# A change to a kernel

A Trainium2 kernel in raw Bass. Each change is traced through the code before it is run; then its result is given, and at the end why.

## The inputs

From the reference program:

~~~python
kernel_name = 'mk_recurrent_d2_jaxref_r8_6eb784'
~~~

The reference program's inputs, by name, type and shape:

~~~text
L0_attn_x: float32 [4, 256, 256]
L0_attn_W_qkv: float32 [768, 256]
L0_attn_W_out: float32 [256, 256]
L0_ffn_lut: float32 [16]
L0_ffn_gate_idx: int32 [688, 256]
L0_ffn_up_idx: int32 [688, 256]
L0_ffn_down_idx: int32 [256, 688]
L1_attn_Wq: float32 [256, 256]
L1_attn_Wk: float32 [256, 256]
L1_attn_Wv: float32 [256, 256]
L1_attn_Wo: float32 [256, 256]
L1_ffn_gate_w: float32 [64, 256]
L1_ffn_w_gate: float32 [64, 176, 256]
L1_ffn_w_up: float32 [64, 176, 256]
L1_ffn_w_down: float32 [64, 256, 176]
L1_ffn_sh_gate: float32 [352, 256]
L1_ffn_sh_up: float32 [352, 256]
L1_ffn_sh_down: float32 [256, 352]
~~~

## The kernel

This version passes the check below. Parts that the changes do not touch are left out, as marked.

~~~python
from contextlib import ExitStack
import concourse.bass as bass
from concourse import mybir
P = 128
F32 = mybir.dt.float32
BF16 = mybir.dt.bfloat16
I32 = mybir.dt.int32
U32 = mybir.dt.uint32
ALU = mybir.AluOpType
ACT = mybir.ActivationFunctionType
AX = mybir.AxisListType
B, S, D = 4, 256, 256
N = B * S
NT = N // P
DC = D // P
HALF = 512
NH = N // HALF
HEAD0 = 16
OUT0_SCALE = HEAD0 ** -0.5
ATT_EPS = 1e-9
LN_EPS = 1e-5
INTER = 688
LUT = 16
FT = -(-INTER // P)
QKV_ORDER = [2, 3, 0, 1, 4, 5]
HEAD1 = 8
E = 64
TOPK = 6
CAP = 2 * (-(-N * TOPK // E))
F = 176
FS = 352
FST = -(-FS // P)
ROW = D + 2
FA = 112
FC = F - FA
REST = CAP - P
PAIRS = E // 2
UNROLL = 4
TURNS = PAIRS // UNROLL
REGION = N + 2 * P
REGIONS = 2
QUARTERS = 4
FAR = 65536.0
def fsize(t):
    return min(P, INTER - t * P)
def fssize(t):
    return min(P, FS - t * P)
def program(nc, x_d, wqkv_d, wout_d, lut_d, gidx_d, uidx_d, didx_d, wq_d, wk_d, wv_d, wo_d,
            gate_d, wgu_d, wda_d, wdc_d, shg_d, shu_d, shd_d, out_d, stage=2):
    ctx = ExitStack()
    with ctx:
        def sb(name, shape, dt=F32):
            return ctx.enter_context(nc.sbuf_tensor(name, shape, dt))
        def sem(name):
            return ctx.enter_context(nc.semaphore(name))
        ps = ctx.enter_context(nc.psum_tensor("ps", [P, 8, 512], F32))
        x_sb = sb("x_sb", [P, NT, D])
        xT = sb("xT", [P, DC, N])
        stats = sb("stats", [P, NT, 6])
        mv = sb("mv", [P, NT, 2])
        rstd = sb("rstd", [P, NT])
        R = sb("R", [P, 12900])
        gu_idx = R[:, 0:2752].bitcast(I32).rearrange("p (g c o) -> p g c o", g=2, c=DC)
        didx = R[:, 2752:4288].bitcast(I32).rearrange("p (f o) -> p f o", f=FT)
        onehot0 = R[:, 4288:4800].bitcast(BF16).rearrange("p (b n) -> p b n", b=2)
        bidx = R[:, 5312:6688].bitcast(BF16).rearrange("p (g c o) -> p g c o", g=2, c=DC)
        bdidx = R[:, 6688:7456].bitcast(BF16)
        dmask = R[:, 7456:9760].bitcast(BF16).rearrange("p (b n) -> p b n", b=3)
        dterm = R[:, 9760:9760 + 2 * FT * D].rearrange("p (b n) -> p b n", b=2)
        rows = R[:, 0:NT * TOPK * ROW].rearrange("p (t k r) -> p t k r", t=NT, k=TOPK)
        A = sb("A", [P, 8704])
        q_sb = A[:, 0:2048].rearrange("p (c n) -> p c n", c=DC)
        k_sb = A[:, 2048:4096].rearrange("p (c n) -> p c n", c=DC)
        kv_sb = A[:, 4096:6144].rearrange("p (c n) -> p c n", c=DC)
        qe_sb = A[:, 6144:8192].rearrange("p (c n) -> p c n", c=DC)
        mixed = A[:, 0:2048].rearrange("p (t d) -> p t d", t=NT)
        shared = A[:, 2048:4096].rearrange("p (t d) -> p t d", t=NT)
        scores = A[:, 4096:4608].rearrange("p (t e) -> p t e", t=NT)
        place = A[:, 4608:5120].rearrange("p (t e) -> p t e", t=NT)
        chosen = A[:, 5120:5376].bitcast(BF16).rearrange("p (t e) -> p t e", t=NT)
        onehot = A[:, 5376:6912].bitcast(BF16).rearrange("p (t k e) -> p t k e", t=NT, k=TOPK)
        picked = A[:, 6912:8448].rearrange("p (t k e) -> p t k e", t=NT // 2, k=TOPK)
        xe = A[:, 4096:4096 + 8 * ROW].rearrange("p (b e j r) -> p b e j r", b=2, e=2, j=2)
        xeT = A[:, 6160:6160 + 1536].rearrange("p (b e c n) -> p b e c n", b=2, e=2, c=DC)
        ha = A[:, 7696:7696 + 768].rearrange("p (b e n) -> p b e n", b=2, e=2)
        H = sb("H", [P, 6144])
        wqkv = H[:, 0:1536].rearrange("p (c m) -> p c m", c=DC)
        h0 = H[:, :].rearrange("p (f n) -> p f n", f=FT)
        qk = H[:, 0:4096].rearrange("p (t n) -> p t n", t=NT)
        vT = H[:, 4096:6144].rearrange("p (c n) -> p c n", c=DC)
        h1 = H[:, 0:FST * N].rearrange("p (f n) -> p f n", f=FST)
        hc = H[:, 4096:4096 + 768].rearrange("p (b e n) -> p b e n", b=2, e=2)
        W = sb("W", [P, 4288])
        wgu0 = W[:, 0:2752].rearrange("p (g c o) -> p g c o", g=2, c=DC)
        wd0 = W[:, 2752:4288].rearrange("p (f o) -> p f o", f=FT)
        wqk = W[:, 0:1024].rearrange("p (c m) -> p c m", c=DC)
        wv = W[:, 1024:1536].rearrange("p (c m) -> p c m", c=DC)
        wo = W[:, 1536:2048].rearrange("p (c m) -> p c m", c=DC)
        shg = W[:, 2048:2752].rearrange("p (c m) -> p c m", c=DC)
        shu = W[:, 2752:3456].rearrange("p (c m) -> p c m", c=DC)
        shd = W[:, 3456:4224].rearrange("p (f m) -> p f m", f=FST)
        wout = sb("wout", [P, DC, D])
        L = sb("L", [P, 4096])
        keep = L[:, 0:1024]
        silu0 = L[:, 1024:2048].rearrange("p (b n) -> p b n", b=2)
        gate0 = L[:, 2048:4096].rearrange("p (t d) -> p t d", t=NT)
        xn0 = gate0
        attn = L[:, 0:2048].rearrange("p (b c n) -> p b c n", b=B, c=DC)
        vmix = L[:, 2048:3072].rearrange("p (b c n) -> p b c n", b=2, c=DC)
        silu1 = L[:, 3072:4096].rearrange("p (b n) -> p b n", b=2)
        ye = L[:, 0:2048].rearrange("p (b e j d) -> p b e j d", b=2, e=2, j=2)
        sg = L[:, 2048:3584].rearrange("p (b e j n) -> p b e j n", b=2, e=2, j=2)
        ring = sb("ring", [P, UNROLL, 2 * DC * 2 * F + 4 * D])
        rgu = [ring[:, u, 0:2 * DC * 2 * F].rearrange("p (e c m) -> p e c m", e=2, c=DC) for u in range(UNROLL)]
        rda = [ring[:, u, 1408:1920].rearrange("p (e d) -> p e d", e=2) for u in range(UNROLL)]
        rdc = [ring[:, u, 1920:2432].rearrange("p (e d) -> p e d", e=2) for u in range(UNROLL)]
        sums = R[:, 0:REGIONS * NT * D].rearrange("p (g t d) -> p g t d", g=REGIONS, t=NT)
        zeros = sb("zeros", [P, 2 * ROW])
        gatew = sb("gatew", [P, DC, E])
        before = sb("before", [P, P], BF16)
        ones = sb("ones", [P, P], BF16)
        ie = sb("ie", [P, E])
        first_slot = sb("first_slot", [P, E])
        token = sb("token", [P, NT])
        spare = sb("spare", [P, 2, 2])
        peak = sb("peak", [P, NT])
        total = sb("total", [P, NT])
        top = sb("top", [P, NT, 8])
        top_i = sb("top_i", [P, NT, 8], U32)
        top_f = sb("top_f", [P, NT, TOPK])
        addr = sb("addr", [P, NT, TOPK])
        addr_u = sb("addr_u", [P, NT * TOPK], U32)
        amax = sb("amax", [P, B, DC])
        asum = sb("asum", [P, B, DC])
        target = sb("target", [P, UNROLL, 2, 2], U32)
        weight = sb("weight", [P, UNROLL, 2, 2])
        count = sb("count", [P, E])
        many = sb("many", [P, E])
        nth = sb("nth", [P, E])
        kinds = sb("kinds", [P, PAIRS], I32)
# ... lines 141 to 146 left out
        s_lut = sem("s_lut")
        s_gidx = [sem("s_gidx"), sem("s_uidx")]
        s_didx = sem("s_didx")
        s_pool = sem("s_pool")
# ... lines 151 to 163 left out
        s_kv = sem("s_kv")
        s_att = sem("s_att")
        s_dec = sem("s_dec")
        s_bidx = sem("s_bidx")
        s_dmask = sem("s_dmask")
        s_dterm = sem("s_dterm")
        s_dsum = sem("s_dsum")
        s_scan = sem("s_scan")
        s_prod = sem("s_prod")
        s_sg0 = sem("s_sg0")
        s_gu = sem("s_gu")
        s_sg = sem("s_sg")
        s_h = sem("s_h")
        s_d = sem("s_d")
        s_o = sem("s_o")
        s_g = sem("s_g")
        s_x1 = sem("s_x1")
        s_zero = sem("s_zero")
        s_fill = sem("s_fill")
        s_cst1 = sem("s_cst1")
        s_gatew = sem("s_gatew")
        s_w1a = sem("s_w1a")
        s_w1b = sem("s_w1b")
        s_xn1 = sem("s_xn1")
        s_rows = sem("s_rows")
        s_log = sem("s_log")
        s_sub = sem("s_sub")
        s_exp = sem("s_exp")
        s_mask = sem("s_mask")
        s_pos = sem("s_pos")
        s_addr = sem("s_addr")
        s_sizes = sem("s_sizes")
        s_scat = sem("s_scat")
        s_job = sem("s_job")
        s_fa = sem("s_fa")
        s_fd = sem("s_fd")
        s_nmax = sem("s_nmax")
        s_at = sem("s_at")
        s_gu1 = sem("s_gu1")
        s_sg1 = sem("s_sg1")
        s_h1 = sem("s_h1")
        s_we = [sem(f"s_we{u}") for u in range(UNROLL)]
        s_xe = [sem(f"s_xe{b}") for b in range(2)]
        s_te = sem("s_te")
        s_te0 = sem("s_te0")
        s_te1 = sem("s_te1")
        s_meta = sem("s_meta")
        s_gue = sem("s_gue")
        s_ue = sem("s_ue")
        s_se = sem("s_se")
        s_he = sem("s_he")
        s_de = sem("s_de")
        s_ya = sem("s_ya")
        s_base = sem("s_base")
        s_add = [sem(f"s_add{e}") for e in range(2)]
        s_more = [sem(f"s_more{e}") for e in range(2)]
        s_go = sem("s_go")
        s_added = sem("s_added")
        s_sum = [sem(f"s_sum{i}") for i in range(QUARTERS)]
        s_fin = sem("s_fin")
        s_gate1 = sem("s_gate1")
        s_mul = sem("s_mul")
        s_res = sem("s_res")
        s_res_last = sem("s_res_last")
        s_out = sem("s_out")
        x_t = x_d.rearrange("b (t p) d -> p (b t) d", p=P)
        out_t = out_d.rearrange("b (t p) d -> p (b t) d", p=P)
        CUT = [(0, 2 * P), (2 * P, 4 * P)]
        LAST = (4 * P, INTER)
        NL = 2 * DC * (INTER - 4 * P)
        TILES = [0, 1, 4, 5, 2, 3]
        GU = [(f, hf) for f in TILES for hf in range(NH)]
        def adds(n):
            return n // LUT * (LUT - 1) + n % LUT
        BETWEEN = [
            {1: (None, None), **{k: (None,) for k in range(2, 16)}},
            {k: (None,) for k in (2, 4, 7, 10, 12, 14)},
            {2: (None,), 5: (0, None), 8: (None,), 9: (1,), 12: (None,), 13: (2,), 15: (None,)},
            {2: (3, None), 5: (None,), 6: (4,), 8: (None,), 9: (5,), 11: (None,), 12: (6,), 14: (None,), 15: (7,)},
        ]
        TERMS_QKV = 16
        TERMS_BEFORE = 6
        TERMS_SILU = [1, 1, 1, 1, 2, 1, 2, 1, 0, 0, 0, 0]
        half = [slice(hf * HALF, (hf + 1) * HALF) for hf in range(NH)]
        TH = NT // NH
        JOBS = ([("qk", t) for t in range(NT)] + [("v", i) for i in range(DC * NH)] + [("score", b) for b in range(B)]
                + [("vmix", b) for b in range(B)] + [("mixed", b) for b in range(B)] + [("shared", b) for b in range(B)])
        BY_DVE = ("vmix",)
        POSITIONS_BEFORE = {("qk", 5): 0, ("score", 0): 1}
        def bank_free(eng, j):
            if j >= 4:
                by_dve = JOBS[j - 4][0] in BY_DVE
                n = sum((kind in BY_DVE) == by_dve for kind, _ in JOBS[:j - 3])
                eng.wait_ge(s_fd if by_dve else s_fa, n)
        GU1 = [(f, hf) for f in range(FST) for hf in range(NH)]
        slots = nc.dram_tensor("slots", (E * CAP, ROW), F32, kind="Internal").ap()
        sums_d = nc.dram_tensor("sums", (REGIONS * REGION, D), F32, kind="Internal").ap()
        slots_p = slots.rearrange("(q e s) r -> q e s r", e=2, s=CAP)
        sums_t = sums_d.rearrange("(g a p) d -> p g a d", p=P, g=REGIONS)
        SCAT = NT * TOPK
        block = ctx.enter_context(nc.Block())
        def turns(eng, body):
            with eng.Fori(0, TURNS - 1) as i:
                body(i * UNROLL, i, False)
            body((TURNS - 1) * UNROLL, TURNS - 1, True)
        def slots_in(e, n):
            return ps[:, e, 0:DC * CAP].rearrange("p (c n) -> p c n", c=DC)[:, :, 0:n]
        def full_of(eng, pair):
            both = eng.value_load(kinds[P - 1:P, bass.ds(pair, 1)], min_val=0, max_val=3)
            return both > 1, eng.snap(both % 2, min_val=0, max_val=1) > 0
        def full_number(eng, pair, e):
            return eng.value_load(sizes[P - 1:P, bass.ds(2 * pair + e, 1)], min_val=0, max_val=PAIRS)
        def by_size(eng, full, step):
            with eng.If(full):
                step(P, REST)
            with eng.Else():
                step(P, 0)
        def linker(eng, s):
            n = [0]
            def link(ins):
                n[0] += 1
                ins.then_inc(s, 1)
                eng.wait_ge(s, n[0])
            return link
        @block.sync
        def _(sp):
            for t in range(0, NT, 2):
                sp.dma_start(x_sb[:, t:t + 2], x_t[:, t:t + 2]).then_inc(s_xin[t // 2], 16)
            sp.dma_start(gu_idx[:, 0], gidx_d.rearrange("(c p) o -> p c o", p=P)).then_inc(s_gidx[0], 16)
            sp.dma_start(wqkv, wqkv_d.rearrange("(c p) m -> p c m", p=P)).then_inc(s_wqkv, 16)
            sp.dma_start(gu_idx[:, 1], uidx_d.rearrange("(c p) o -> p c o", p=P)).then_inc(s_gidx[1], 16)
            sp.dma_start(didx[:, 0:FT - 1],
                         didx_d[0:(FT - 1) * P].rearrange("(f p) o -> p f o", p=P)).then_inc(s_didx, 16)
            sp.wait_ge(s_pad, 1)
            sp.dma_start(didx[0:fsize(FT - 1), FT - 1], didx_d[(FT - 1) * P:INTER]).then_inc(s_didx, 16)
            sp.dma_start(wout[:], wout_d.rearrange("(c p) m -> p c m", p=P)).then_inc(s_wout, 16)
            if stage == 0:
                sp.wait_ge(s_x1, NT // 2)
                sp.dma_start(out_t, x_sb[:]).then_inc(s_out, 16)
                sp.wait_ge(s_out, 16)
                return
            sp.wait_ge(s_zero, 1)
            RP = E * CAP // P
            sp.dma_start(slots.rearrange("(p a b) r -> p a (b r)", p=P, b=2),
                         zeros[:].unsqueeze(1).broadcast_to((P, RP // 2, 2 * ROW))).then_inc(s_fill, 16)
            SR = REGIONS * REGION // P
            sp.dma_start(sums_d.rearrange("(p a b) r -> p a (b r)", p=P, b=2),
                         zeros[:, 0:2 * D].unsqueeze(1).broadcast_to((P, SR // 2, 2 * D))).then_inc(s_fill, 16)
            sp.dma_start(gatew[:], gate_d.rearrange("(c p) m -> p c m", p=P)).then_inc(s_gatew, 16)
            def load_weights(q, u):
                sp.dma_start(rgu[u], wgu_d[q]).then_inc(s_we[u], 16)
                sp.dma_start(rda[u][0:FA], wda_d[q]).then_inc(s_we[u], 16)
                sp.dma_start(rdc[u][0:FC], wdc_d[q]).then_inc(s_we[u], 16)
            def load_slots(q, b, full):
                for e in range(2):
                    def load(first, rest):
                        sp.dma_start(xe[0:first, b, e, 0], slots_p[q, e, 0:first]).then_inc(s_xe[b], 16)
                        if rest:
                            sp.dma_start(xe[0:rest, b, e, 1], slots_p[q, e, P:CAP]).then_inc(s_xe[b], 16)
                        else:
                            sp.sem_inc(s_xe[b], 16)
                    by_size(sp, full[e], load)
# ... lines 326 to 341 left out
            def body(q, turn, last):
                for u in range(UNROLL):
                    if u < UNROLL - 2 or not last:
                        sp.wait_ge(s_te, 2 * q + (2 * u + 2))
                        sp.wait_ge(s_meta, 2 * q + (2 * u + 2))
                        load_slots(q + (u + 2), u % 2, full_of(sp, q + (u + 2)))
                    if not last:
                        sp.wait_ge(s_de, 2 * q + (2 * u + 2))
                        load_weights(q + (u + UNROLL), u)
# ... lines 351 to 364 left out
        def _(pool):
# ... lines 366 to 384 left out
            for n in range(2 * LUT):
# ... lines 386 to 390 left out
                if n < LUT:
                    acc = wgu0[:, :, :, LAST[0]:LAST[1]].rearrange("p g c o -> p (g c) o")
                    term = dterm[:, n % 2, 0:NL].rearrange("p (g o) -> p g o", g=2 * DC)
                else:
                    acc, term = wd0.rearrange("p f o -> p (f o)"), dterm[:, n % 2]
                pool.tensor_tensor(acc, acc, term, ALU.add).then_inc(s_dsum, 1)
            for hf in range(NH):
                for c in range(DC):
# ... lines 399 to 406 left out
            if not stage:
                return
            pool.wait_ge(s_fill, 32)
            for t in range(NT):
# ... lines 411 to 413 left out
                for k in range(TOPK):
                    n = t * TOPK + k
                    pool.indirect_dma_start(
                        out=slots, out_offset=bass.IndirectOffsetOnAxis(ap=addr_u[:, n:n + 1], axis=0),
                        in_=rows[:, t, k], in_offset=None, bounds_check=E * CAP - 1, oob_is_err=False
                    ).then_inc(s_scat, 16)
            pool.wait_ge(s_sizes, 1)
            pool.wait_ge(s_base, 16 * B)
            def landed(e, pair, n):
                def wait(first, rest):
                    pool.wait_ge(s_add[e], 16 * n)
                    pool.sem_inc(s_go)
                    if rest:
                        pool.wait_ge(s_more[e], 16 * number)
                        pool.sem_inc(s_go)
                number = full_number(pool, pair, e)
                by_size(pool, number > 0, wait)
            def body(q, turn, last):
                for u in range(UNROLL):
                    for e in range(2):
                        def add(first, rest):
                            pool.wait_ge(s_ya, 2 * q + (2 * u + e + 3))
                            for j, m, s in ((0, first, s_add[e]), (1, rest, s_more[e])):
                                if m:
                                    pool.sem_inc(s_go)
                                    pool.indirect_dma_start(
                                        out=sums_d, in_=ye[0:m, u % 2, e, j], in_offset=None, compute_op=ALU.add,
                                        out_offset=bass.IndirectOffsetOnAxis(ap=target[0:m, u, e, j:j + 1], axis=0)
                                    ).then_inc(s, 16)
# ... lines 443 to 457 left out
        def _(act):
# ... lines 459 to 464 left out
            for g in range(2):
                act.wait_ge(s_gidx[g], 16)
                act.copy(bidx[:, g, :, LAST[0]:LAST[1]], gu_idx[:, g, :, LAST[0]:LAST[1]]).then_inc(s_bidx, 1)
            act.wait_ge(s_didx, 32)
            act.copy(bdidx, didx.rearrange("p f o -> p (f o)")).then_inc(s_bidx, 1)
            act.wait_ge(s_lut, 16)
            terms = iter(range(2 * LUT))
            def term():
# ... lines 473 to 479 left out
                if n == 0:
                    dst = wgu0[:, :, :, LAST[0]:LAST[1]].rearrange("p g c o -> p (g c) o")
                if n == LUT:
                    dst = wd0.rearrange("p f o -> p (f o)")
# ... lines 484 to 508 left out
            if not stage:
                return
            act.wait_ge(s_stat, 2)
            act.activation(rstd[:], rstd[:], ACT.Sqrt).then_inc(s_root, 1)
# ... lines 513 to 519 left out
            def take(j, out):
                act.wait_ge(s_job, j + 1)
                act.copy(out, ps[:, j % 4]).then_inc(s_fa, 1)
            def take_slots(b, n, full):
                def take(first, rest):
                    act.wait_ge(s_te, n)
                    act.copy(xeT[:, b, 0, :, 0:first + rest], slots_in(0, first + rest)).then_inc(s_te0, 1)
                by_size(act, full, take)
# ... lines 528 to 542 left out
                            m = fssize(f)
                            act.wait_ge(s_gu1, i + 1)
                            if i >= 2:
                                act.wait_ge(s_h1, i - 1)
                            act.activation(silu1[0:m, i % 2], ps[0:m, 4 + 2 * (i % 2)], ACT.Silu).then_inc(s_sg1, 1)
                elif kind in ("mixed", "shared"):
                    if (kind, n) == JOBS[-1]:
                        act.wait_ge(s_sizes, 1)
                        take_slots(0, 1, full_of(act, 0)[0])
                    out = mixed if kind == "mixed" else shared
                    take(j, out[:, 2 * n:2 * n + 2].rearrange("p t d -> p (t d)"))
                    if kind == "shared":
                        if n == 0:
                            act.wait_ge(s_fill, 32)
                        act.wait_ge(s_fa, sum(kind not in BY_DVE for kind, _ in JOBS[:j + 1]))
                        act.dma_start(sums_t[:, 0, 2 + 2 * n:4 + 2 * n], shared[:, 2 * n:2 * n + 2]).then_inc(s_base, 16)
            def body(q, turn, last):
                full = full_of(act, q)
                for u in range(UNROLL):
                    b = u % 2
                    if u < UNROLL - 1 or not last:
                        next_full = full_of(act, q + (u + 1))
                    for e in range(2):
                        def silus(first, rest):
                            n = first + rest
                            act.wait_ge(s_gue, 2 * q + (2 * u + e + 1))
                            gates = ps[0:FA, 2 + 2 * e, 0:2 * CAP].rearrange("p (j n) -> p j n", j=2)
                            act.activation(sg[0:FA, b, e, :, 0:n], gates[:, :, 0:n], ACT.Silu).then_inc(s_se, 1)
                        by_size(act, full[e], silus)
                    if u < UNROLL - 1 or not last:
                        take_slots(1 - b, 2 * q + (2 * u + 3), next_full[0])
                    for e in range(2):
                        def weigh(first, rest):
                            act.wait_ge(s_de, 2 * q + (2 * u + e + 1))
                            act.wait_ge(s_added, q + (u + 1))
                            for j, m in ((0, first), (1, rest)):
                                if m:
                                    ins = act.activation(ye[0:m, b, e, j], ps[0:m, 6 + e, j * D:(j + 1) * D], ACT.Copy,
                                                         scale=weight[0:m, u, e, j:j + 1])
                            ins.then_inc(s_ya, 1)
                        by_size(act, full[e], weigh)
                    full = next_full
            act.sem_inc(s_ya, 2)
            turns(act, body)
            for i in range(QUARTERS):
                act.wait_ge(s_fin, i + 1)
                v = sums[:, 0, 2 * i:2 * i + 2]
                act.activation(v, v, ACT.Silu).then_inc(s_gate1, 1)
        @block.tensor
        def _(pe):
            def transposes(xn, ready):
                for t in range(NT):
                    pe.wait_ge(ready, t + 1)
                    for c in range(DC):
                        mm = pe.transpose(ps[:, 2 * c + t // TH, (t % TH) * P:(t % TH + 1) * P],
                                          xn(t)[:, c * P:(c + 1) * P], ident[:])
                    mm.then_inc(s_tr, 1)
            pe.wait_ge(s_ident, 1)
            transposes(lambda t: xn0[:, t], s_xn)
            pe.wait_ge(s_wqkv, 16)
            for i in range(3 * DC * NH):
                m, hf = QKV_ORDER[i // NH], i % NH
                pe.wait_ge(s_xTa, hf + 1)
                pe.wait_ge(s_xTb, hf + 1)
                if i >= 4:
                    pe.wait_ge(s_e, i - 3)
                for c in range(DC):
                    mm = pe.matmul(ps[:, 4 + i % 4], wqkv[:, c, m * P:(m + 1) * P], xT[:, c, half[hf]],
                                   start=c == 0, stop=c == DC - 1)
                mm.then_inc(s_qkv, 1)
            for j, (f, hf) in enumerate(GU):
                m = fsize(f)
                if f * P >= LAST[0]:
                    pe.wait_ge(s_dsum, LUT - 1)
                else:
                    pe.wait_ge(s_dec, 2 * (f // 2 + 1))
                if j >= 2:
                    pe.wait_ge(s_h, j - 1)
                for g in range(2):
                    for c in range(DC):
                        mm = pe.matmul(ps[0:m, 2 * (j % 2) + g], wgu0[:, g, c, f * P:f * P + m],
                                       xT[:, c, half[hf]], start=c == 0, stop=c == DC - 1)
                mm.then_inc(s_gu, 1)
            pe.wait_ge(s_dsum, 2 * (LUT - 1))
            pe.wait_ge(s_h, len(GU))
            pe.wait_ge(s_kv, DC * NH)
            pe.wait_ge(s_wout, 16)
            for hf in range(NH):
                tiles = range(hf * TH, (hf + 1) * TH)
                for t in tiles:
                    for f in range(FT):
                        m = fsize(f)
                        mm = pe.matmul(ps[:, 4 + t // 2, t % 2 * D:(t % 2 + 1) * D], h0[0:m, f, t * P:(t + 1) * P],
                                       wd0[0:m, f], start=f == 0, stop=f == FT - 1)
                    if t % 2:
                        mm.then_inc(s_d, 1)
                pe.wait_ge(s_att, DC * (hf + 1))
                for t in tiles:
                    for c in range(DC):
                        mm = pe.matmul(ps[:, t // 2, t % 2 * D:(t % 2 + 1) * D], kv_sb[:, c, t * P:(t + 1) * P],
                                       wout[:, c], start=c == 0, stop=c == DC - 1)
                    if t % 2:
                        mm.then_inc(s_o, 1)
            if not stage:
                return
            transposes(lambda t: rows[:, t, 0], s_xn1)
            pe.wait_ge(s_gatew, 16)
            for hf in range(NH):
                pe.wait_ge(s_xTa, NH + hf + 1)
                pe.wait_ge(s_xTb, NH + hf + 1)
                for t in range(hf * TH, (hf + 1) * TH):
                    for c in range(DC):
                        mm = pe.matmul(ps[:, 4 + 2 * hf, t % TH * E:(t % TH + 1) * E], xT[:, c, t * P:(t + 1) * P],
                                       gatew[:, c], start=c == 0, stop=c == DC - 1)
                mm.then_inc(s_log, 1)
            def positions(hf):
                out = ps[:, 5 + 2 * hf, 0:TH * E]
                first, end = hf * TH, (hf + 1) * TH
                pe.wait_ge(s_mask, hf + 1)
                pe.matmul(out, before[:], chosen[:, first:end].rearrange("p t e -> p (t e)"), start=True, stop=False)
                for t in range(end - 1):
                    after = max(t + 1, first)
                    mm = pe.matmul(out[:, (after - first) * E:], ones[:],
                                   chosen[:, t:t + 1].broadcast_to((P, end - after, E)), start=False, stop=t == end - 2)
                mm.then_inc(s_pos, 1)
            pe.wait_ge(s_cst1, 1)
            pe.wait_ge(s_w1a, 16 * 5)
            def transpose_slots(b, e, uses, full):
                def transpose(first, rest):
                    for j, m in ((0, first), (1, rest)):
                        if m:
                            for c in range(DC):
                                lo = c * CAP + j * P
                                mm = pe.transpose(ps[:, e, lo:lo + m], xe[0:m, b, e, j, c * P:(c + 1) * P], ident[0:m, 0:m])
                    mm.then_inc(s_te, 1)
                if e == 0:
                    pe.wait_ge(s_xe[b], 64 * uses)
                by_size(pe, full, transpose)
            for j, (kind, n) in enumerate(JOBS):
                bank = ps[:, j % 4]
                if (kind, n) in POSITIONS_BEFORE:
                    positions(POSITIONS_BEFORE[kind, n])
                if (kind, n) == JOBS[-1]:
                    pe.wait_ge(s_fa, sum(kind not in BY_DVE for kind, _ in JOBS[:-2]))
                    pe.wait_ge(s_sizes, 1)
                    full = full_of(pe, 0)
                    for e in range(2):
                        transpose_slots(0, e, 1, full[e])
                bank_free(pe, j)
                if kind == "qk":
                    for c in range(DC):
# ... lines 694 to 741 left out
            def body(q, turn, last):
                full = full_of(pe, q)
                for u in range(UNROLL):
                    b = u % 2
                    pe.wait_ge(s_we[u], 48 * turn + 48)
                    for e in range(2):
                        def gate_up(first, rest):
                            n = first + rest
                            pe.wait_ge((s_te0, s_te1)[e], q + (u + 1))
                            for out, lo, m, s in ((ps[0:FA, 2 + 2 * e, 0:n], 0, FA, None),
                                                  (ps[:, 2 + 2 * e, CAP:CAP + n], 2 * FA, 2 * FC, s_gue),
                                                  (ps[0:FA, 3 + 2 * e, 0:n], FA, FA, s_ue)):
                                for c in range(DC):
                                    mm = pe.matmul(out, rgu[u][:, e, c, lo:lo + m], xeT[:, b, e, c, 0:n],
                                                   start=c == 0, stop=c == DC - 1)
                                if s is not None:
                                    mm.then_inc(s, 1)
                        by_size(pe, full[e], gate_up)
                    if u < UNROLL - 1 or not last:
                        next_full = full_of(pe, q + (u + 1))
                        for e in range(2):
                            transpose_slots(1 - b, e, 2 * turn + ((u + 1) // 2 + 1), next_full[e])
                    for e in range(2):
                        def down(first, rest):
                            if e == 0:
                                pe.wait_ge(s_ya, 2 * q + (2 * u + 2))
                            pe.wait_ge(s_he, 2 * q + (2 * u + e + 1))
                            for j, m in ((0, first), (1, rest)):
                                if m:
                                    out, slot = ps[0:m, 6 + e, j * D:(j + 1) * D], slice(j * P, j * P + m)
                                    pe.matmul(out, ha[0:FA, b, e, slot], rda[u][0:FA, e], start=True, stop=False)
                                    mm = pe.matmul(out, hc[0:FC, b, e, slot], rdc[u][0:FC, e], start=False, stop=True)
                            mm.then_inc(s_de, 1)
                        by_size(pe, full[e], down)
                    full = next_full
            turns(pe, body)
        @block.vector
        def _(dve):
            link = linker(dve, s_dve)
            def layernorm(layer, ready, write):
                for t in range(NT):
                    if ready is not None:
                        dve.wait_ge(ready[t // 2], 16)
                    else:
                        dve.wait_ge(s_x1, t // 2 + 1)
                    ins = dve.bn_stats(stats[:, t], x_sb[:, t])
                link(ins)
                for t in range(NT):
                    ins = dve.bn_aggr(mv[:, t], stats[:, t])
                link(ins)
                dve.tensor_scalar(rstd[:], mv[:, :, 1], LN_EPS, None, ALU.add).then_inc(s_stat, 1)
                dve.wait_ge(s_root, layer + 1)
                link(dve.reciprocal(rstd[:], rstd[:]))
                for t in range(NT):
                    write(t)
            layernorm(0, s_xin, lambda t: dve.tensor_scalar(
                xn0[:, t], x_sb[:, t], mv[:, t, 0:1], rstd[:, t:t + 1], ALU.subtract, ALU.mult).then_inc(s_xn, 1))
            for hf in range(NH):
                dve.wait_ge(s_tr, TH * (hf + 1))
                dve.tensor_copy(xT[:, 0, half[hf]], ps[:, hf]).then_inc(s_xTa, 1)
            def inner(j):
                f, hf = GU[j]
                m = fsize(f)
                dve.wait_ge(s_sg, j + 1)
                dve.tensor_tensor(h0[0:m, f, half[hf]], ps[0:m, 2 * (j % 2) + 1], silu0[0:m, j % 2],
                                  ALU.mult).then_inc(s_h, 1)
            masks = iter(range(2 * LUT))
            def term_mask():
                n = next(masks)
                if n in (0, LUT):
                    dve.wait_ge(s_bidx, 2 if n == 0 else 3)
                if n >= 3:
                    dve.wait_ge(s_dterm, n - 2)
                if n < LUT:
                    src = bidx[:, :, :, LAST[0]:LAST[1]].rearrange("p g c o -> p (g c) o")
                    dst = dmask[:, n % 3, 0:NL].rearrange("p (g o) -> p g o", g=2 * DC)
                else:
                    src, dst = bdidx, dmask[:, n % 3]
                dve.tensor_scalar(dst, src, float(n % LUT), None, ALU.is_equal).then_inc(s_dmask, 1)
            def look_up(g, cut, between):
                lo, hi = cut
                w = hi - lo
                idx = bidx[:, g, :, lo:hi]
                acc = wgu0[:, g, :, lo:hi]
                def mask(k):
                    return onehot0[:, k % 2, 0:DC * w].rearrange("p (c o) -> p c o", c=DC)
                link(dve.tensor_copy(idx, gu_idx[:, g, :, lo:hi]))
                dve.tensor_scalar(acc, idx, 0.0, lut[:, 0:1], ALU.is_equal, ALU.mult)
                link(dve.tensor_scalar(mask(1), idx, 1.0, None, ALU.is_equal))
                for k in range(1, LUT):
                    if k + 1 < LUT:
                        dve.tensor_scalar(mask(k + 1), idx, float(k + 1), None, ALU.is_equal)
                    ins = dve.scalar_tensor_tensor(acc, mask(k), lut[:, k:k + 1], acc, ALU.mult, ALU.add)
                    if k < LUT - 1:
                        link(ins)
                    else:
                        ins.then_inc(s_dec, 1)
                    for j in between.get(k, ()):
                        term_mask() if j is None else inner(j)
            dve.wait_ge(s_lut, 16)
            for n in range(4):
                dve.wait_ge(s_gidx[n % 2], 16)
                look_up(n % 2, CUT[n // 2], BETWEEN[n])
            def phi(relu, exp, c):
                link(dve.tensor_scalar(exp[:, c], exp[:, c], 1.0, -1.0, ALU.min, ALU.add))
                return dve.scalar_tensor_tensor(relu[:, c], exp[:, c], 1.0, relu[:, c], ALU.add, ALU.add)
            def times_k(c):
                for hf in range(NH):
                    i = 2 * DC * NH + c * NH + hf
                    dve.wait_ge(s_qkv, i + 1)
                    dve.tensor_tensor(kv_sb[:, c, half[hf]], ps[:, 4 + i % 4], k_sb[:, c, half[hf]],
                                      ALU.mult).then_inc(s_kv, 1)
            dve.wait_ge(s_e, 2 * DC * NH)
            dve.wait_ge(s_keep, 1)
            link(phi(k_sb, kv_sb, 0))
            times_k(0)
            link(phi(k_sb, kv_sb, 1))
            inner(8)
            times_k(1)
            for c in range(DC):
                dve.wait_ge(s_kv, (c + 1) * NH)
                dve.tensor_tensor_scan(k_sb[:, c], keep, k_sb[:, c], 0.0, ALU.mult, ALU.add)
                inner(9 + 2 * c)
                dve.tensor_tensor_scan(kv_sb[:, c], keep, kv_sb[:, c], 0.0, ALU.mult, ALU.add)
                phi(q_sb, qe_sb, c).then_inc(s_scan, 1)
                if c == 0:
                    inner(10)
            for hf in range(NH):
                for c in range(DC):
                    v, w = k_sb[:, c, half[hf]], kv_sb[:, c, half[hf]]
                    dve.wait_ge(s_prod, hf * DC + c + 1)
                    link(dve.tensor_scalar(v, v, ATT_EPS, None, ALU.add))
                    link(dve.reciprocal(v, v))
                    dve.tensor_tensor(w, w, v, ALU.mult).then_inc(s_att, 1)
            for i in range(NT // 2):
                gate = gate0[:, 2 * i:2 * i + 2].rearrange("p t d -> p (t d)")
                dve.wait_ge(s_g, i + 1)
                dve.wait_ge(s_o, i + 1)
                dve.scalar_tensor_tensor(gate, ps[:, i], OUT0_SCALE, gate, ALU.mult, ALU.mult).then_inc(s_sg0, 1)
            if not stage:
                return
            layernorm(1, None, lambda t: dve.tensor_scalar(
                rows[:, t, 0, 0:D], x_sb[:, t], mv[:, t, 0:1], rstd[:, t:t + 1],
                ALU.subtract, ALU.mult).then_inc(s_xn1, 1))
            for hf in range(NH):
                dve.wait_ge(s_tr, NT + TH * (hf + 1))
                dve.tensor_copy(xT[:, 0, half[hf]], ps[:, hf]).then_inc(s_xTa, 1)
            tiles_of = [range(hf * TH, (hf + 1) * TH) for hf in range(NH)]
            def logits_of(hf):
                return ps[:, 4 + 2 * hf, 0:TH * E].rearrange("p (t e) -> p t e", t=TH)
            def subtract_peak(hf):
                ts = slice(hf * TH, (hf + 1) * TH)
                dve.wait_ge(s_log, hf + 1)
                link(dve.tensor_reduce(peak[:, ts], logits_of(hf), AX.X, ALU.max))
                dve.tensor_tensor(scores[:, ts], logits_of(hf), peak[:, ts].unsqueeze(2).broadcast_to((P, TH, E)),
                                  ALU.subtract).then_inc(s_sub, 1)
            def choose(hf):
                ts = slice(hf * TH, (hf + 1) * TH)
                dve.wait_ge(s_exp, hf + 1)
                link(dve.tensor_reduce(total[:, ts], scores[:, ts], AX.X, ALU.add))
                link(dve.reciprocal(total[:, ts], total[:, ts]))
                link(dve.tensor_tensor(scores[:, ts], scores[:, ts], total[:, ts].unsqueeze(2).broadcast_to((P, TH, E)),
                                       ALU.mult))
                for t in tiles_of[hf]:
                    ins = dve.max(top[:, t], scores[:, t])
                link(ins)
                for t in tiles_of[hf]:
                    ins = dve.max_index(top_i[:, t], top[:, t], scores[:, t])
                link(ins)
                link(dve.tensor_copy(top_f[:, ts], top_i[:, ts, 0:TOPK]))
                link(dve.tensor_tensor(onehot[:, ts].rearrange("p t k e -> p (t k) e"),
                                       ie[:].unsqueeze(1).broadcast_to((P, TH * TOPK, E)),
                                       top_f[:, ts].rearrange("p t k -> p (t k)").unsqueeze(2)
                                       .broadcast_to((P, TH * TOPK, E)), ALU.is_equal))
                with nc.allow_low_precision(reason="0 or 1"):
                    dve.tensor_reduce(chosen[:, ts], onehot[:, ts].rearrange("p t k e -> p t e k"), AX.X,
                                      ALU.add).then_inc(s_mask, 1)
            def fill_rows(hf):
                ts = slice(hf * TH, (hf + 1) * TH)
                link(dve.tensor_reduce(total[:, ts], top[:, ts, 0:TOPK], AX.X, ALU.add))
                link(dve.tensor_scalar(total[:, ts], total[:, ts], 1e-20, None, ALU.add))
                link(dve.reciprocal(total[:, ts], total[:, ts]))
                dve.tensor_tensor(rows[:, ts, :, D + 1], top[:, ts, 0:TOPK],
                                  total[:, ts].unsqueeze(2).broadcast_to((P, TH, TOPK)), ALU.mult)
                dve.tensor_copy(rows[:, ts, :, D], token[:, ts].unsqueeze(2).broadcast_to((P, TH, TOPK)))
# ... lines 927 to 946 left out
            for hf in range(NH):
                choose(hf)
                fill_rows(hf)
                address(hf)
            link(dve.tensor_scalar(many[:], count[:], float(P), None, ALU.is_gt))
            dve.scalar_tensor_tensor(kinds[:], many[:, 0:E:2], 2.0, many[:, 1:E:2], ALU.mult, ALU.add)
            for e in range(2):
# ... lines 954 to 957 left out
            for n in range(B):
                j = first_score + n
                dve.wait_ge(s_job, j + 1)
                link(dve.tensor_reduce(amax[:, n], ps[:, j % 4].rearrange("p (c f) -> p c f", c=DC), AX.X, ALU.max))
                dve.tensor_scalar(amax[:, n], amax[:, n], -HEAD1 ** -0.5, None, ALU.mult).then_inc(s_nmax, 1)
            for n in range(B):
                dve.wait_ge(s_fa, first_score + n + 1)
                link(dve.reciprocal(asum[:, n], asum[:, n]))
                for c in range(DC):
                    ins = dve.tensor_scalar(attn[:, n, c], attn[:, n, c], asum[:, n, c:c + 1], None, ALU.mult)
                ins.then_inc(s_at, 1)
            for i, (f, hf) in enumerate(GU1):
# ... lines 970 to 980 left out
            def take_slots(u, uses, n, added, full):
                b = u % 2
                for e in (1, 0):
                    def take(first, rest):
# ... lines 985 to 988 left out
                        if e == 1:
                            dve.wait_ge(s_xe[b], 64 * uses)
                        if e == 1 and added is not None:
                            dve.wait_ge(s_added, added)
                        for j, m in ((0, first), (1, rest)):
# ... lines 994 to 998 left out
                    by_size(dve, full[e], take)
            take_slots(0, 1, 2, None, full_of(dve, 0))
            def body(q, turn, last):
                full = full_of(dve, q)
# ... lines 1003 to 1007 left out
                        def inners(first, rest):
                            n = first + rest
                            dve.wait_ge(s_se, 2 * q + (2 * u + e + 1))
                            dve.tensor_tensor(hc[0:FC, b, e, 0:n], ps[FC:2 * FC, 2 + 2 * e, CAP:CAP + n],
                                              sg[0:FC, b, e, 1, 0:n], ALU.mult)
                            dve.wait_ge(s_ue, 2 * q + (2 * u + e + 1))
                            dve.tensor_tensor(ha[0:FA, b, e, 0:n], ps[0:FA, 3 + 2 * e, 0:n], sg[0:FA, b, e, 0, 0:n],
                                              ALU.mult).then_inc(s_he, 1)
# ... lines 1016 to 1022 left out
            def finish(i):
                ts = quarter[i]
                dve.wait_ge(s_gate1, i + 1)
                dve.tensor_tensor(sums[:, 0, ts], sums[:, 0, ts], mixed[:, ts], ALU.mult).then_inc(s_mul, 1)
                if i == QUARTERS - 1:
                    dve.wait_ge(s_mul, QUARTERS)
                    dve.tensor_tensor(x_sb[:, ts], x_sb[:, ts], sums[:, 0, ts], ALU.add).then_inc(s_res_last, 1)
# ... lines 1030 to 1035 left out
def kernel(**inputs):
# ... lines 1037 to 1039 left out
    def T(name):
        return np.asarray(inputs[name]).swapaxes(-1, -2)
    PR, CH = PAIRS, DC
    wg, wu, wd = T("L1_ffn_w_gate"), T("L1_ffn_w_up"), T("L1_ffn_w_down")
# ... lines 1044 to 1056 left out
    args = [nc.dram_tensor(f"in_{n}", a.shape, mybir.dt.from_np(a.dtype), kind="ExternalInput").ap()
            for n, a in arrays.items()]
    out = nc.dram_tensor("out", (B, S, D), F32, kind="ExternalOutput").ap()
    program(nc, *args, out, stage=STAGE)
    r = run(nc, [{f"in_{n}": a for n, a in arrays.items()}], core_ids=[0])
    return r.results[0]["out"]
STAGE = 1
~~~

## The check

Each version is built for the chip and then run in the instruction-level simulator with its race detector on. The run must end, and the outputs must be finite and agree with the reference within bounds. A version can fail by a data race, a semaphore race, a deadlock, NaN or inf, wrong values, a read of memory that it has not written, or a refusal by the build. The simulator fills memory that was never written with NaN and refuses most reads of bytes that still belong to an earlier tile.

## Change 1, to the kernel above

~~~diff
--- before.py
+++ after.py
@@ -62,7 +62,7 @@
         R = sb("R", [P, 12900])
         gu_idx = R[:, 0:2752].bitcast(I32).rearrange("p (g c o) -> p g c o", g=2, c=DC)
         didx = R[:, 2752:4288].bitcast(I32).rearrange("p (f o) -> p f o", f=FT)
-        onehot0 = R[:, 4288:4800].bitcast(BF16).rearrange("p (b n) -> p b n", b=2)
+        onehot0 = R[:, 4288:5312].bitcast(BF16).rearrange("p (b n) -> p b n", b=2)
         bidx = R[:, 5312:6688].bitcast(BF16).rearrange("p (g c o) -> p g c o", g=2, c=DC)
         bdidx = R[:, 6688:7456].bitcast(BF16)
         dmask = R[:, 7456:9760].bitcast(BF16).rearrange("p (b n) -> p b n", b=3)
@@ -236,10 +236,11 @@
         def adds(n):
             return n // LUT * (LUT - 1) + n % LUT
         BETWEEN = [
-            {1: (None, None), **{k: (None,) for k in range(2, 16)}},
-            {k: (None,) for k in (2, 4, 7, 10, 12, 14)},
-            {2: (None,), 5: (0, None), 8: (None,), 9: (1,), 12: (None,), 13: (2,), 15: (None,)},
-            {2: (3, None), 5: (None,), 6: (4,), 8: (None,), 9: (5,), 11: (None,), 12: (6,), 14: (None,), 15: (7,)},
+            {1: (None, None), 2: (None,), 3: (None, None), 4: (None,), 5: (None, None), 6: (None,), 7: (None, None),
+             8: (None,), 9: (None, None), 10: (None,), 11: (None,), 12: (None,), 13: (None, None), 14: (None,),
+             15: (None, None)},
+            {1: (None,), 2: (0,), 3: (None,), 4: (1, None), 5: (2,), 6: (None,), 7: (3, None), 8: (4,), 9: (None,),
+             10: (5, None), 11: (6,), 12: (None,), 13: (7, None), 14: (None,)},
         ]
         TERMS_QKV = 16
         TERMS_BEFORE = 6
@@ -615,7 +616,7 @@
                 if f * P >= LAST[0]:
                     pe.wait_ge(s_dsum, LUT - 1)
                 else:
-                    pe.wait_ge(s_dec, 2 * (f // 2 + 1))
+                    pe.wait_ge(s_dec, f // 2 + 1)
                 if j >= 2:
                     pe.wait_ge(s_h, j - 1)
                 for g in range(2):
@@ -818,14 +819,13 @@
                 else:
                     src, dst = bdidx, dmask[:, n % 3]
                 dve.tensor_scalar(dst, src, float(n % LUT), None, ALU.is_equal).then_inc(s_dmask, 1)
-            def look_up(g, cut, between):
+            def look_up(cut, between):
                 lo, hi = cut
                 w = hi - lo
-                idx = bidx[:, g, :, lo:hi]
-                acc = wgu0[:, g, :, lo:hi]
+                idx, acc = (v[:, :, :, lo:hi].rearrange("p g c o -> p (g c) o") for v in (bidx, wgu0))
                 def mask(k):
-                    return onehot0[:, k % 2, 0:DC * w].rearrange("p (c o) -> p c o", c=DC)
-                link(dve.tensor_copy(idx, gu_idx[:, g, :, lo:hi]))
+                    return onehot0[:, k % 2, 0:2 * DC * w].rearrange("p (g o) -> p g o", g=2 * DC)
+                link(dve.tensor_copy(idx, gu_idx[:, :, :, lo:hi].rearrange("p g c o -> p (g c) o")))
                 dve.tensor_scalar(acc, idx, 0.0, lut[:, 0:1], ALU.is_equal, ALU.mult)
                 link(dve.tensor_scalar(mask(1), idx, 1.0, None, ALU.is_equal))
                 for k in range(1, LUT):
@@ -839,9 +839,10 @@
                     for j in between.get(k, ()):
                         term_mask() if j is None else inner(j)
             dve.wait_ge(s_lut, 16)
-            for n in range(4):
-                dve.wait_ge(s_gidx[n % 2], 16)
-                look_up(n % 2, CUT[n // 2], BETWEEN[n])
+            for g in range(2):
+                dve.wait_ge(s_gidx[g], 16)
+            for cut, between in zip(CUT, BETWEEN):
+                look_up(cut, between)
             def phi(relu, exp, c):
                 link(dve.tensor_scalar(exp[:, c], exp[:, c], 1.0, -1.0, ALU.min, ALU.add))
                 return dve.scalar_tensor_tensor(relu[:, c], exp[:, c], 1.0, relu[:, c], ALU.add, ALU.add)
~~~

### Trace

1. The diff, hunk by hunk.
 - `onehot0` grows from R[4288:4800] to R[4288:5312], still with b=2.
 - `BETWEEN` shrinks from four dicts to two. It places `term_mask()` (semaphore `s_dmask`, buffers `dmask`) and `inner(j)` (waits `s_sg`, increments `s_h`).
 - PE's GU wait changes from `s_dec >= 2 * (f // 2 + 1)` to `s_dec >= f // 2 + 1`.
 - `look_up` loses `g` and handles both g in one pass, over `bidx`, `wgu0` and `gu_idx`.
 - The caller waits for both `s_gidx` first, then runs two look-ups, one per cut.

2. Does the wider `onehot0` fit? R[4288:5312] is 1024 fp32 words, which is 2048 bf16 elements, or 1024 per b. A mask needs 2*DC*w = 2*2*256 = 1024, so it fills its half exactly. `bidx` starts at 5312 and `didx` ends at 4288, so no printed view alive then shares words 4800 to 5311. `rows` covers them, but its first printed DVE writes come in the second layernorm, later in the same queue and behind that layernorm's links, whose waits cover the earlier DVE work. This closes.

3. Are the new views legal? In `bidx`, `wgu0` and `gu_idx` the c stride is 688 and the g stride is 1376 = 2*688. So `(g c)` merges into four steps of 688, with 256 elements inside. The mask view is [P, 4, 256], the same shape. All operands are in SBUF and start at partition 0. The conversion from int32 to bf16 holds small indices exactly, as the values compared are 0 to 15.

4. Do the masks race with the accumulation? At trip k, `mask(k+1)` writes half (k+1)%2 while the accumulation reads half k%2. The accumulation of k-1 read the half now being overwritten, and `link(ins)` waited for it. At k=1, masks 1 and the first `acc` write precede a link on the same engine. The Trainium skill (VectorE: DVE Perf Modes) says the pipeline flush does not make a same-engine read-after-write safe. Each read of `acc` does follow a link: k=1 follows the link on `mask(1)`, k=8 the link on k=7, k=15 the link on k=14. The second look-up's first link also stands between accumulation 15 of the first and the new `mask(1)`.

5. Does the `s_dec` count match? Each look-up increments it once, at k=15, for a total of 2. The first covers columns 0:256, tiles 0 and 1, and PE waits for 1. The second covers 256:512, tiles 2 and 3, and PE waits for 2. Tiles 4 and 5 wait on `s_dsum >= 15`. No printed wait asks for 3 or 4. `s_gidx[0]` and `s_gidx[1]` are both waited for at 16 before the first copy.

6. Are there 32 term masks and eight inners? New first dict: k=1 to 15 gives 2,1,2,1,2,1,2,1,2,1,1,1,2,1,2 = 22. New second dict: None at k=1,3,4,6,7,9,10,12,13,14 = 10. The total is 32, which matches `iter(range(2 * LUT))`. Inners 0 to 7 appear in order at k=2,4,5,7,8,10,11,13, and `inner(8)` onwards follow outside. The totals agree, which leaves the interleaving open.

7. How many masks has DVE issued before each inner? The old dicts give:
 - inner 0 after 23, inner 1 after 25, inner 2 after 26, inner 3 after 27;
 - inner 4 after 29, inner 5 after 30, inner 6 after 31, inner 7 after 32.
 The new dicts give:
 - k=1 makes 23, then inner 0;
 - k=3 makes 24, then inner 1 at k=4; its None makes 25, then inner 2 at k=5;
 - k=6 makes 26, then inner 3 at k=7; its None makes 27, then inner 4 at k=8;
 - k=9 makes 28, then inner 5; the None of k=10 makes 29, then inner 6 at k=11;
 - k=12 makes 30, then inner 7 at k=13, ahead of that trip's None.

8. How many terms must ACT have run before each Silu? The ACT loop and the waits of `term` are left out. What is printed is `TERMS_QKV = 16`, `TERMS_BEFORE = 6` and `TERMS_SILU = [1, 1, 1, 1, 2, 1, 2, 1, 0, ...]`. They sum to 16+6+10 = 32, one per mask, with 22 before the Silus as the names say. Term n consumes mask n, so it needs n+1 masks.
 - If entry j runs after Silu j, Silus 0 to 7 follow 22,23,24,25,26,28,29,31 terms.
 - If entry j runs before Silu j, they follow 23,24,25,26,28,29,31,32 terms.
 The old mask counts 23,25,26,27,29,30,31,32 cover both readings.

9. Do the new counts 23,24,25,26,27,28,29,30 cover them?
 - After-reading: inners 0 to 6 are covered, with 28 against 28 at inner 5 and 29 against 29 at inner 6. Inner 7 has 30 masks, and Silu 7 stands behind 31 terms.
 - Before-reading: inner 4 already falls short, with 27 masks against 28 terms.
 Take the milder reading. DVE sits in `dve.wait_ge(s_sg, 8)` inside `inner(7)`. Mask 30 is the None that follows it at k=13, so DVE has not issued it. ACT sits in term 30 wanting `s_dmask` at 31, and Silu 7, the one that raises `s_sg` to 8, is later in the same ACT queue. The Trainium skill's PSUM page calls the ScalarE and VectorE queues strict FIFO, so neither side can pass its blocked entry.

10. Could PE or Pool free the pair? `s_dmask` is raised only by DVE in the printed code, and the eighth `s_sg` comes from ACT's Silu 7. PE's later tiles wait on `s_h` and on `s_dec >= 2`, and both sit behind the same DVE wait. No printed path opens the cycle.

11. The reverse direction: mask n waits `s_dterm >= n - 2`. Mask 21 in the first look-up needs 19 terms, and ACT runs 22 before any Silu, so that side holds.

12. Weighing: layout, masks, `s_dec` and shapes close. The mask schedule moved while the printed ACT schedule did not, and under either placement of `TERMS_SILU` entries a term needs a mask queued behind an inner that needs a later Silu. The cycle does not depend on timing, so a hang is expected at inner 7 or earlier. The left-out ACT loop is the remaining doubt.

Verdict before the run: it deadlocks (chance of passing: 14 in 100).

### Result

The version deadlocked.

~~~text
DeadlockException: Deadlock detected!
simulate(): machine quiescent with 9 timeline(s) still parked — deadlock:
  Core 0: DVE waits for ACT, ACT waits for DVE.
  The program has branches, so an instruction said to be still to come may never run.
  Core 0: DVE is stuck at I-4419 (TensorTensor, kernel.py:807): s_sg (Sem135) is 7 and must be >= 8. ACT I-1970 (Activation, kernel.py:503) would add 1, but comes 3 instructions after I-1966, where ACT is stuck; 4 more instructions would add to it.
  Core 0: ACT is stuck at I-1966 (EventSemaphore, just before kernel.py:485): s_dmask (Sem128) is 30 and must be >= 31. DVE I-4421 (TensorScalarPtr, kernel.py:821) would add 1, but comes 1 instruction after I-4419, where DVE is stuck; 1 more instruction would add to it.
  Core 0: PL is stuck at I-683 (EventSemaphore, just before kernel.py:397): s_dterm (Sem129) is 30 and must be >= 31. ACT I-1967 (Activation, kernel.py:485) would add 1, but comes 1 instruction after I-1966, where ACT is stuck; 1 more instruction would add to it.
  Core 0: SP is stuck at I-80 (DMACopy, kernel.py:330): s_gu (Sem134) is 8 and must be >= 12. PE I-2939 (Matmult, kernel.py:624) would add 1, but comes 4 instructions after I-2935, where PE is stuck; 3 more instructions would add to it.
  Core 0: PE is stuck at I-2935 (EventSemaphore, just before kernel.py:624): s_dec (Sem126) is 1 and must be >= 2. DV
~~~

## Trying a fix

Step 9, in its milder reading, found this: DVE's `inner(7)` wants `s_sg` at 8 and holds 7, while ACT's term wants `s_dmask` at 31 and holds 30. The repair must issue mask 30 first; swapping the entry at k=13 keeps every total and both merged look-ups.

~~~diff
--- before.py
+++ after.py
@@ -241,5 +241,5 @@
              15: (None, None)},
             {1: (None,), 2: (0,), 3: (None,), 4: (1, None), 5: (2,), 6: (None,), 7: (3, None), 8: (4,), 9: (None,),
-             10: (5, None), 11: (6,), 12: (None,), 13: (7, None), 14: (None,)},
+             10: (5, None), 11: (6,), 12: (None,), 13: (None, 7), 14: (None,)},
         ]
         TERMS_QKV = 16
~~~

Inner 7 now follows 31 masks, which matches the 31 terms likely ahead of Silu 7. Mask 30 needs `s_dterm` at 28, and the message shows 30 reached, so the swap closes no reverse cycle. Inners 5 and 6 keep exact counts, which the failed run passed. The total stays 32. What remains is a race or a fault later in the kernel that the deadlock hid; the earlier layout checks make that less likely. Chance of passing: 88 in 100.

The patched version passed the check.

The run confirms the swap: the version passes in the simulator; the patched version was not run on a chip. The patch cures the fault, and both merged look-ups stay. It gives up only issuing `inner(7)` ahead of mask 30. "must issue mask 30 first" is too strong: the seventh and eighth entries of `TERMS_SILU` could likely trade places instead, though ACT's loop is left out and no run tested that.

## Why change 1 failed

Before an inner, DVE must have issued as many masks as ACT has terms ahead of the matching Silu. The rule comes from the code and the PSUM page of the Trainium skill: the ScalarE and VectorE queues are strict FIFO. In the first kernel all 32 masks preceded `inner(7)`, which protected it. The cycle depends on no timing, so a chip would hang too (not run).

The trace in hindsight. The verdict was right. Step 9 decided it, resting on the counts of steps 7 and 8; these deciding steps hold. Steps 8 and 9 rested on the left-out ACT loop and carried two readings. The failed run settles that the entry for j runs after Silu j: DVE got past inner 4 with 27 masks, which the other reading forbids. The repaired counts 23, 24, 25, 26, 27, 28, 29, 31 meet 22, 23, 24, 25, 26, 28, 29, 31. The patched version passes with the wider `onehot0`, the merged views and the new `s_dec` waits, so steps 2 to 5 stand in the simulator.

To carry over. When a change reorders helper work placed between waits on one engine, tabulate for each wait how many helper items come before it. Compare that with how many the other engine must consume before it raises the awaited semaphore, since equal totals do not exclude a cycle.
